# A change to a kernel

A Trainium2 kernel in raw Bass. Each change is traced through the code before it is run; then its result is given, and at the end why.

## The inputs

From the reference program:

~~~python
kernel_name = 'mk_perceiver_d1_seqx_r4_b6d09a'
~~~

The reference program's inputs, by name, type and shape:

~~~text
x: float32 [1, 128, 512]
ctx_2048: float32 [1, 12544, 512]
L0_xattn_Wq: float32 [512, 2048]
L0_xattn_Wk: float32 [512, 2048]
L0_xattn_Wv: float32 [512, 2048]
L0_xattn_Wo: float32 [2048, 512]
L0_attn_log_decay: float32 [16]
L0_attn_Wq: float32 [512, 512]
L0_attn_Wk: float32 [512, 512]
L0_attn_Wv: float32 [512, 512]
L0_attn_Wo: float32 [512, 512]
L0_attn_Wg1: float32 [512, 32]
L0_attn_Wg2: float32 [32, 512]
L0_attn_norm_w: float32 [512]
L0_ffn_w1: float32 [2048, 512]
L0_ffn_b1: float32 [2048]
L0_ffn_ln_g: float32 [2048]
L0_ffn_ln_b: float32 [2048]
L0_ffn_w2: float32 [512, 2048]
L0_ffn_b2: float32 [512]
~~~

## The kernel

This version passes the check below. Parts that the changes do not touch are left out, as marked.

~~~python
from contextlib import ExitStack
import concourse.bass as bass
from concourse import mybir
P = 128
D = 512
KC = D // P
H = 16
HD = 128
SKV = 12544
CT = 7
CW = CT * P
NCH = SKV // CW
NU = NCH * H
PIECES = H
CHW = KC * CW + CT * D
PW = CHW // PIECES
QW = 4 * PW
F = 2048
AH = 16
AHD = D // AH
WP = 16
LAG = 2
PREP = 12
ABS0 = PREP
W0 = ABS0 + 2 * WP + 13
FIN = NU - H
EPS = 1e-5
CTX_SCALE = 4.0
Q_SCALE = 16.0
P_SCALE = 2.0 ** 15
EXP_SCALE = float(HD) ** -0.5 / (CTX_SCALE * Q_SCALE)
BIG = 1e30
MAGIC = 1.5 * 2.0 ** 23
ALU = mybir.AluOpType
ACT = mybir.ActivationFunctionType
# ... lines 36 to 38 left out
AX = mybir.AxisListType
ds = bass.ds
def perceiver_layer(nc, x_d, ctx_d, qk_d, vo_d, aw_d, wg1_d, wg2_d, w12_d, ld_d, normw_d, b1_d,
                    lng_d, lnb_d, b2_d, ident_d, diff_d, mask_d, out_d):
    es = ExitStack()
    with es:
        def sb(name, cols, dt=F32):
            return es.enter_context(nc.sbuf_tensor(name, [P, cols], dt))
        def pb(name, cols):
            return es.enter_context(nc.psum_tensor(name, [P, cols], F32))
        def sem(name):
            return es.enter_context(nc.semaphore(name))
# ... lines 51 to 53 left out
        raw = sb("raw", 2 * QW)
        prob = sb("prob", CW)
        pp = sb("pp", 2 * CW, F16)
        pt = sb("pt", 2 * 2 * CW, F16)
        tern = sb("tern", 2 * WP * D, BF16)
# ... lines 59 to 62 left out
        identb = sb("identb", P, BF16)
        xin = sb("xin", D)
        x1 = sb("x1", D)
        x2 = sb("x2", D)
# ... lines 67 to 75 left out
        rl = sb("rl", 1)
        wabs = sb("wabs", 2 * WP)
        wsc = sb("wsc", 8)
        st = sb("st", 64)
# ... lines 80 to 82 left out
        QLO = H * D
        CPAR = 2 * CHW
        CLO = CHW
        NAT = KC * CW
        ring_qk = tern[:, :].bitcast(F32)
        SL = 2 * D
        ring_vo = ctxbuf
        aw_q = ctxbuf[:, 4 * SL:4 * SL + KC * D]
        aw_k, aw_v, aw_o = (ctxbuf[:, CHW + n * KC * D:CHW + (n + 1) * KC * D] for n in range(3))
        decay = raw[:, 0:AH * P]
        b1b = qbuf[:, 0:F]
        lngb = qbuf[:, F:2 * F]
        lnbb = qbuf[:, 2 * F:3 * F]
        b2b = qbuf[:, 3 * F:3 * F + D]
        nwb = qbuf[:, 3 * F + D:3 * F + 2 * D]
        xt = x2
        un = sb("un", D)
        ut = sb("ut", D)
        ot = sb("ot", P)
        qt = sb("qt", HD)
        mhalf = sb("mhalf", AH)
        def slot(k, n=1):
            return acc[:, k * D:(k + n) * D]
        ps_s = pb("ps_s", 1024)
        ps_t = pb("ps_t", 1024)
        ps_u = pb("ps_u", 512)
        ps_a = pb("ps_a", 512)
        ps_b = pb("ps_b", 512)
        ps_c = pb("ps_c", 512)
        in_x = sem("in_x")
        in_const = sem("in_const")
        in_qk = [sem(f"in_qk{k}") for k in range(4)]
        in_vo = [sem(f"in_vo{k}") for k in range(4)]
        in_ctx0 = [sem(f"in_ctx0{k}") for k in range(4)]
        in_ctx = sem("in_ctx")
        sp_step = sem("sp_step")
        in_pt = sem("in_pt")
        in_w = [sem(f"in_w{k}") for k in range(2)]
        in_wq = [sem(f"in_wq{k}") for k in range(2)]
        in_aw = sem("in_aw")
        in_aw2 = [sem(f"in_aw2{n}") for n in range(3)]
        in_bc = sem("in_bc")
        zeroed = sem("zeroed")
        dve = sem("dve")
        lnx = sem("lnx")
        lna = sem("lna")
        ydone = sem("ydone")
        ytp = sem("ytp")
        ytc = sem("ytc")
# ... lines 132 to 178 left out
        f_sq = sem("f_sq")
        f_q = sem("f_q")
# ... lines 181 to 184 left out
        h_exp = sem("h_exp")
        h_silu = sem("h_silu")
        h_gelu = sem("h_gelu")
        h_norm = sem("h_norm")
        h_sq = sem("h_sq")
        f2_q = sem("f2_q")
        f2_tp = sem("f2_tp")
        f2_tc = sem("f2_tc")
# ... lines 193 to 197 left out
        def _(sp):
# ... lines 199 to 202 left out
            for k in range(2):
                sp.dma_start(raw[:, k * QW:(k + 1) * QW], ctx_d[k]).then_inc(in_ctx0[k], 16)
            for k in range(2, 4):
                sp.dma_start(ring_qk[:, k * SL:(k + 1) * SL], qk_d[k]).then_inc(in_qk[k], 16)
            for n in range(2, 4):
                sp.wait_ge(ctx_lo, 4 * (n - 1))
                sp.dma_start(raw[:, (n % 2) * QW:(n % 2 + 1) * QW], ctx_d[n]).then_inc(in_ctx0[n], 16)
            sp.dma_start(diff[:, :], diff_d).then_inc(in_const, 16)
            sp.dma_start(mask[:, :], mask_d).then_inc(in_const, 16)
# ... lines 212 to 214 left out
            for n in range(4, 6):
                sp.wait_ge(ctx_lo, 4 * (n - 1))
                if n > 4:
                    sp.wait_ge(in_ctx, 16)
                sp.dma_start(raw[:, (n % 2) * QW:(n % 2 + 1) * QW], ctx_d[n]).then_inc(in_ctx, 16)
            def prob_t(j, free=True):
                sp.wait_ge(lo_done, j + 1)
                sp.sem_inc(sp_step, 1)
                if free:
                    sp.wait_ge(u_done, j - 1)
                    sp.sem_inc(sp_step, 1)
                at = (j % 2) * 2 * CW
                sp.dma_start_transpose(pt[:, ds(at, 2 * CW)].rearrange("p (t q) -> p t q", q=P),
                                       pp[:, :]).then_inc(in_pt, 16)
            def load_ctx(i, k):
                sp.wait_ge(ctx_lo, i + PIECES + 1)
                sp.wait_ge(in_ctx, 4 * (i - 3) + 32)
                sp.dma_start(raw[:, k * QW:(k + 1) * QW], ctx_d[(i + 21) // 4]).then_inc(in_ctx, 16)
            prob_t(0, False)
            prob_t(1, False)
            for lo, hi in ((0, 7), (7, 11), (11, 25)):
                with sp.Fori(lo, hi) as g:
                    for k in range(8):
# ... lines 238 to 241 left out
                        if lo == 7:
                            n = i - (W0 - 1)
                            for q in range(2):
                                sp.wait_ge(in_w[q], 16 * (WP + 1))
                            sp.wait_ge(w_quant, n + (1 if k == 0 else 0))
                            sp.dma_start(wst[:, (k % 2) * D:(k % 2 + 1) * D], w12_d[n]).then_inc(in_wq[k % 2], 16)
            with sp.Fori(NU - 24, FIN) as i:
# ... lines 249 to 263 left out
            for dst, src, n in ((nwb, normw_d, D), (b1b, b1_d, F), (lngb, lng_d, F), (lnbb, lnb_d, F), (b2b, b2_d, D)):
                sp.dma_start(dst, src.rearrange("(o n) -> o n", o=1).to_broadcast([P, n])).then_inc(in_bc, 16)
            sp.wait_ge(res, 1)
            sp.dma_start(out_d, slot(15)).then_inc(stored, 16)
            sp.wait_ge(stored, 16)
        @block.gpsimd
        def _(pool):
            nc.gpsimd.memset(acc[:, :], 0.0).then_inc(acc_done, 1)
            nc.gpsimd.memset(nmax[:, 0:H], BIG).then_inc(zeroed, 1)
            nc.gpsimd.memset(mx[:, 1:2], 0.0).then_inc(q_lo, 1)
            nc.gpsimd.memset(lsum[:, 0:H], 0.0).then_inc(zeroed, 1)
            nc.gpsimd.memset(mhalf[:, :], -0.5).then_inc(zeroed, 1)
            pool.wait_ge(zeroed, 3)
            def rsqrt_guess(n, out, var, w):
                pool.wait_ge(lnx, n)
                nc.gpsimd.tensor_tensor(out, var, mhalf[:, 0:w], ALU.pow).then_inc(lna, 1)
            rsqrt_guess(1, st[:, 9:10], st[:, 8:9], 1)
            pool.wait_ge(w_sum, 1)
            nc.gpsimd.partition_all_reduce(wsc[:, 2:4], wsc[:, 0:2], P, bass.bass_isa.ReduceOp.add).then_inc(w_all, 1)
            rsqrt_guess(2, st[:, 9:10], st[:, 8:9], 1)
            rsqrt_guess(3, ms[:, 2 * AH:3 * AH], ms[:, AH:2 * AH], AH)
            for n in range(4, 8):
                rsqrt_guess(n, st[:, 9:10], st[:, 8:9], 1)
        @block.scalar
        def _(act):
            for k in range(2):
                act.dma_start(wst[:, k * D:(k + 1) * D], w12_d[k]).then_inc(in_w[k], 16)
            act.wait_ge(ytp, 1)
            nc.scalar.activation(xt[:, :], ps_t[:, 0:D], ACT.Copy).then_inc(ytc, 1)
            def q_copy(h):
                act.wait_ge(q_mm, h + 1)
                nc.scalar.activation(qt[:, :], ps_a[:, 0:HD], ACT.Copy).then_inc(q_cp, 1)
            def q_hi_part(h, k, load):
                act.wait_ge(qk_mm, h + 1)
                nc.scalar.activation(q16[:, ds(h * D, D)], ps_b[:, :], ACT.Copy, scale=Q_SCALE).then_inc(q_hi, 1)
                if load:
                    act.dma_start(ring_qk[:, k * SL:(k + 1) * SL], qk_d[h + 4]).then_inc(in_qk[k], 16)
            def exp_unit(u, first=False):
                act.wait_ge(nm_done, u + 1)
                if not first:
                    act.wait_ge(lo_done, u)
                nc.scalar.activation(prob[:, :], ps_s[:, 0:CW], ACT.Exp, bias=nmax[:, ds(u + H, 1)], scale=EXP_SCALE,
                                     accum_out=rsum[:, ds(u, 1)]).then_inc(exp_done, 1)
                nc.scalar.activation(alpha[:, ds(u, 1)], nmax[:, ds(u, 1)], ACT.Exp, bias=nmax[:, ds(u + H, 1)],
                                     scale=-1.0).then_inc(al_done, 1)
                act.wait_ge(exp_done, u + 1)
                if not first:
                    act.wait_ge(in_pt, 16 * u)
                nc.scalar.activation(pp[:, 0:CW], prob[:, :], ACT.Copy, scale=P_SCALE).then_inc(hi_done, 1)
            def split_hi(i):
                h = i % H
                act.wait_ge(in_ctx, 16 * (i // 4) + 16)
                nc.scalar.activation(c16[:, ds(((i // H + 1) % 2) * CPAR + h * PW, PW)],
                                     raw[:, ds((h % 8) * PW, PW)], ACT.Copy, scale=CTX_SCALE).then_inc(ctx_hi, 1)
            def main_unit(i):
                act.wait_ge(u_done, i)
                split_hi(i)
                exp_unit(i + LAG)
# ... lines 322 to 324 left out
            for n in range(4):
                act.wait_ge(in_ctx0[n], 16)
                nc.scalar.activation(c16[:, n * QW:(n + 1) * QW], raw[:, (n % 2) * QW:(n % 2 + 1) * QW], ACT.Copy,
                                     scale=CTX_SCALE).then_inc(ctx_hi, 4)
                if n == 1:
                    for h in range(2, 4):
# ... lines 331 to 335 left out
            def prep_group(g, load):
                for k in range(4):
                    i = 4 * g + k
                    q_copy(i + 4)
                    exp_unit(i + LAG)
                    q_hi_part(i + 4, k, load)
                    split_hi(i)
# ... lines 343 to 345 left out
            with act.Fori(0, WP) as g:
                for k in range(2):
# ... lines 348 to 350 left out
                    nc.scalar.activation(un[:, :], wst[:, k * D:(k + 1) * D], ACT.Abs,
                                         accum_out=wabs[:, ds(n, 1)]).then_inc(w_abs, 1)
                    act.wait_ge(w_abs, n + 1)
                    act.dma_start(wst[:, k * D:(k + 1) * D], w12_d[(n + 2) % (2 * WP)]).then_inc(in_w[k], 16)
            with act.Fori(ABS0 + 2 * WP, FIN) as i:
                main_unit(i)
# ... lines 357 to 360 left out
            def u_copy(h):
                act.wait_ge(ut_mm, h + 1)
                nc.scalar.activation(ut[:, :], ps_a[:, :], ACT.Copy).then_inc(ut_cp, 1)
            with act.Fori(0, H - 2 * LAG) as f:
                u_copy(f)
# ... lines 366 to 368 left out
            act.wait_ge(out_mm, H)
            nc.scalar.activation(x1[:, :], ps_c[:, :], ACT.Copy).then_inc(x1_done, 1)
            act.wait_ge(ytp, 2)
            nc.scalar.activation(slot(1), ps_t[:, 0:D], ACT.Copy).then_inc(ytc, 1)
            act.wait_ge(p_mm, 1)
            nc.scalar.activation(g1t[0:AHD, :], ps_a[0:AHD, 0:P], ACT.Copy).then_inc(g1_cp, 1)
            for n, src in enumerate((ps_s[:, 0:D], ps_s[:, D:2 * D])):
                act.wait_ge(p_mm, n + 2)
                nc.scalar.activation(slot(3 + 2 * n), src, ACT.Silu).then_inc(a_silu, 1)
            act.wait_ge(p_mm, 4)
            nc.scalar.activation(slot(12), ps_b[:, :], ACT.Tanh, scale=0.5).then_inc(a_exp, 1)
            act.wait_ge(p_mm, 5)
            nc.scalar.activation(slot(7), ps_a[:, :], ACT.Silu).then_inc(a_silu, 1)
            act.wait_ge(at_mm, 1)
            nc.scalar.activation(slot(1), ps_t[:, 0:D], ACT.Copy).then_inc(at_cp, 1)
            act.wait_ge(ap_mm, 1)
            nc.scalar.activation(x2[:, :], ps_c[:, :], ACT.Copy).then_inc(x2_done, 1)
            act.wait_ge(ydone, 3)
            nc.scalar.activation(slot(1), slot(0), ACT.Square, accum_out=st[:, 16:17]).then_inc(f_sq, 1)
            act.wait_ge(f_tp, 1)
            nc.scalar.activation(prob[:, :].bitcast(BF16)[:, 0:D], ps_a[:, 0:D // 2].bitcast(BF16), ACT.Copy).then_inc(f_tc, 1)
            for n in range(4):
                act.wait_ge(h_done, n + 1)
                nc.scalar.activation(slot(8 + n), slot(n), ACT.Silu).then_inc(h_silu, 1)
            for n in range(4):
                act.wait_ge(h_silu, n + 1)
                nc.scalar.activation(slot(4 + n), slot(8 + n), ACT.Gelu).then_inc(h_gelu, 1)
            for n in range(4):
                act.wait_ge(h_norm, n + 1)
                nc.scalar.activation(slot(8 + n), slot(n), ACT.Square, accum_out=st[:, 20 + n:21 + n]).then_inc(h_sq, 1)
            for n in range(2):
                act.wait_ge(f2_tp, n + 1)
                nc.scalar.activation(prob[:, :].bitcast(BF16)[:, 0:2 * D] if n == 0 else raw[:, 0:D].bitcast(BF16),
                                     ps_t[:, n * D:(n + 1) * D].bitcast(BF16), ACT.Copy).then_inc(f2_tc, 1)
        @block.vector
        def _(v):
            chain = [0]
            def link(ins):
                chain[0] += 1
                ins.then_inc(dve, 1)
                v.wait_ge(dve, chain[0])
            guesses = [0]
            def refine(r, var, tmp):
                guesses[0] += 1
                v.wait_ge(lna, guesses[0])
                link(nc.vector.tensor_tensor(tmp, r, r, ALU.mult))
                link(nc.vector.tensor_tensor(tmp, tmp, var, ALU.mult))
                link(nc.vector.tensor_scalar(tmp, tmp, -0.5, 1.5, ALU.mult, ALU.add))
                link(nc.vector.tensor_tensor(r, r, tmp, ALU.mult))
            def layer_norm(src, dst):
                link(nc.vector.bn_stats(st[:, 0:6], src))
                link(nc.vector.bn_aggr(st[:, 6:8], st[:, 0:6]))
                nc.vector.tensor_scalar(st[:, 8:9], st[:, 7:8], EPS, None, ALU.add).then_inc(lnx, 1)
                refine(st[:, 9:10], st[:, 8:9], st[:, 10:11])
                nc.vector.tensor_scalar(dst, src, st[:, 6:7], st[:, 9:10], ALU.subtract, ALU.mult).then_inc(ydone, 1)
            v.wait_ge(in_x, 32)
            link(nc.vector.tensor_copy(identb[:, :], ident[:, :]))
            layer_norm(xin[:, :], x1[:, :])
            def q_lo_part(h):
                v.wait_ge(q_hi, h + 1)
                nc.vector.scalar_tensor_tensor(q16[:, ds(h * D + QLO, D)], ps_b[:, :], Q_SCALE, q16[:, ds(h * D, D)],
                                               ALU.mult, ALU.subtract).then_inc(q_lo, 1)
            def max_unit(u):
                v.wait_ge(s_done, u + 1)
                nc.vector.reduce_max(mx[:, 0:1], ps_s[:, 0:CW], AX.X).then_inc(mx_done, 1)
                v.wait_ge(mx_done, u + 1)
                nc.vector.scalar_tensor_tensor(nmax[:, ds(u + H, 1)], mx[:, 0:1], -EXP_SCALE, nmax[:, ds(u, 1)],
                                               ALU.mult, ALU.min).then_inc(nm_done, 1)
            def lo_unit(u):
                v.wait_ge(hi_done, u + 1)
                nc.vector.scalar_tensor_tensor(pp[:, CW:2 * CW], prob[:, :], P_SCALE, pp[:, 0:CW], ALU.mult,
                                               ALU.subtract).then_inc(lo_done, 1)
            def split_lo(i):
                h = i % H
                par = ((i // H + 1) % 2) * CPAR
                v.wait_ge(ctx_hi, i + PIECES + 1)
                nc.vector.scalar_tensor_tensor(c16[:, ds(par + CLO + h * PW, PW)], raw[:, ds((h % 8) * PW, PW)],
                                               CTX_SCALE, c16[:, ds(par + h * PW, PW)], ALU.mult,
                                               ALU.subtract).then_inc(ctx_lo, 1)
            def acc_unit(i):
                h = i % H
                v.wait_ge(al_done, i + 1)
                nc.vector.scalar_tensor_tensor(lsum[:, ds(i + H, 1)], lsum[:, ds(i, 1)], alpha[:, ds(i, 1)],
                                               rsum[:, ds(i, 1)], ALU.mult, ALU.add).then_inc(l_done, 1)
                v.wait_ge(u_done, i + 1)
                nc.vector.scalar_tensor_tensor(acc[:, ds(h * D, D)], acc[:, ds(h * D, D)], alpha[:, ds(i, 1)],
                                               ps_u[:, :], ALU.mult, ALU.add).then_inc(acc_done, 1)
            def main_unit(i):
                split_lo(i)
                max_unit(i + LAG)
                lo_unit(i + LAG)
                acc_unit(i)
            for h in range(2):
                q_lo_part(h)
            for n in range(4):
                v.wait_ge(ctx_hi, 4 * (n + 1))
                nc.vector.scalar_tensor_tensor(c16[:, CLO + n * QW:CLO + (n + 1) * QW],
                                               raw[:, (n % 2) * QW:(n % 2 + 1) * QW], CTX_SCALE,
                                               c16[:, n * QW:(n + 1) * QW], ALU.mult, ALU.subtract).then_inc(ctx_lo, 4)
                if n == 1:
                    for h in range(2, 4):
# ... lines 470 to 482 left out
            with v.Fori(PREP, W0 - 12) as i:
                main_unit(i)
            v.wait_ge(w_abs, 2 * WP)
            nc.vector.tensor_reduce(wsc[:, 0:2], wabs[:, :].rearrange("p (m n) -> p m n", m=2), AX.X,
                                    ALU.add).then_inc(w_sum, 1)
            nc.vector.memset(mx[:, 1:2], 0.0).then_inc(w_quant, 1)
            with v.Fori(W0 - 12, W0 - 8) as i:
# ... lines 490 to 495 left out
            for m in range(2):
                with v.Fori(0, WP // 2) as g:
                    for k in range(2):
                        n = 2 * g + (m * WP + k)
                        main_unit(n + W0)
                        piece = wst[:, k * D:(k + 1) * D]
                        v.wait_ge(in_wq[k], 16 * g + 16 * (1 + m * WP // 2))
                        nc.vector.tensor_scalar(piece, piece, wsc[:, 4 + m:5 + m], MAGIC, ALU.mult,
                                                ALU.add).then_inc(w_step, 1)
                        v.wait_ge(w_step, 2 * n + 1)
                        nc.vector.tensor_scalar(piece, piece, -MAGIC, 1.0, ALU.add, ALU.min).then_inc(w_step, 1)
                        v.wait_ge(w_step, 2 * n + 2)
                        nc.vector.tensor_scalar(tern[:, ds(n * D, D)], piece, -1.0, None, ALU.max).then_inc(w_quant, 1)
            with v.Fori(W0 + 2 * WP, FIN) as i:
                main_unit(i)
# ... lines 511 to 521 left out
            def norm_head(f):
                v.wait_ge(l_done, f + (FIN + 1))
                nc.vector.reciprocal(rl[:, :], lsum[:, ds(f + NU, 1)]).then_inc(rl_done, 1)
                v.wait_ge(rl_done, f + 1)
                v.wait_ge(acc_done, f + (FIN + 2))
                nc.vector.tensor_scalar(un[:, :], acc[:, ds(f * D, D)], rl[:, 0:1], 1.0 / (P_SCALE * CTX_SCALE), ALU.mult,
                                        ALU.mult).then_inc(un_done, 1)
            def o_copy(f):
                v.wait_ge(o_mm, f + 1)
                nc.vector.tensor_copy(ot[:, :], ps_b[:, 0:P]).then_inc(o_cp, 1)
# ... lines 532 to 550 left out
            for j in range(4):
                v.wait_ge(sc_mm, j + 1)
                src = (ps_s[:, 0:D], ps_s[:, D:2 * D], ps_t[:, 0:D], ps_t[:, D:2 * D])[j]
                nc.vector.tensor_tensor(slot(8 + j), src, decay[:, j * D:(j + 1) * D], ALU.mult).then_inc(sc_dec, 1)
            v.wait_ge(a_exp, 1)
            v.wait_ge(ao_mm, 1)
            link(nc.vector.scalar_tensor_tensor(slot(13), slot(12), 1.0, ps_u[:, :], ALU.add, ALU.mult))
            link(nc.vector.tensor_tensor(slot(14), slot(13), slot(13), ALU.mult))
            link(nc.vector.tensor_reduce(ms[:, 0:AH], slot(14).rearrange("p (h e) -> p h e", h=AH), AX.X, ALU.add))
            nc.vector.tensor_scalar(ms[:, AH:2 * AH], ms[:, 0:AH], 0.25 / AHD, EPS, ALU.mult, ALU.add).then_inc(lnx, 1)
            v.wait_ge(in_bc, 16 * 5)
            nc.vector.scalar_tensor_tensor(slot(13), slot(13), 0.5, nwb, ALU.mult, ALU.mult)
            refine(ms[:, 2 * AH:3 * AH], ms[:, AH:2 * AH], ms[:, 0:AH])
            nc.vector.tensor_tensor(slot(14).rearrange("p (h e) -> p h e", h=AH),
                                    slot(13).rearrange("p (h e) -> p h e", h=AH),
                                    ms[:, 2 * AH:3 * AH].rearrange("p (h o) -> p h o", o=1).to_broadcast([P, AH, AHD]),
                                    ALU.mult).then_inc(an_done, 1)
            v.wait_ge(x2_done, 1)
            layer_norm(x2[:, :], slot(0))
            def row_scale(y, w):
                refine(st[:, 9:10], st[:, 8:9], st[:, 10:11])
                link(nc.vector.tensor_reduce(st[:, 17:18], y, AX.X, ALU.max, apply_absolute_value=True))
                link(nc.vector.tensor_scalar(st[:, 17:18], st[:, 17:18], st[:, 9:10], 1e-5, ALU.mult, ALU.max))
                link(nc.vector.reciprocal(st[:, 18:19], st[:, 17:18]))
                link(nc.vector.tensor_scalar(st[:, 18:19], st[:, 18:19], 127.0, None, ALU.mult))
                link(nc.vector.tensor_scalar(st[:, 19:20], st[:, 17:18], 1.0 / 127.0, wsc[:, 6 + w:7 + w], ALU.mult,
                                             ALU.mult))
            v.wait_ge(f_sq, 1)
            nc.vector.tensor_scalar(st[:, 8:9], st[:, 16:17], 1.0 / D, EPS, ALU.mult, ALU.add).then_inc(lnx, 1)
            v.wait_ge(ydone, 3)
            row_scale(slot(0), 0)
            link(nc.vector.tensor_scalar(slot(1), slot(0), st[:, 9:10], st[:, 18:19], ALU.mult, ALU.mult))
            link(nc.vector.tensor_scalar(slot(1), slot(1), MAGIC, MAGIC + 127.0, ALU.add, ALU.min))
            nc.vector.tensor_scalar(slot(2)[:, 0:D // 2].bitcast(BF16), slot(1), MAGIC - 128.0, MAGIC, ALU.max,
                                    ALU.subtract).then_inc(f_q, 1)
            for n in range(4):
                v.wait_ge(h_mm, n + 1)
                src = (ps_s[:, 0:D], ps_s[:, D:2 * D], ps_t[:, 0:D], ps_t[:, D:2 * D])[n]
                nc.vector.scalar_tensor_tensor(slot(n), src, st[:, 19:20], b1b[:, n * D:(n + 1) * D], ALU.mult,
                                               ALU.add).then_inc(h_done, 1)
            for n in range(4):
                v.wait_ge(h_gelu, n + 1)
                link(nc.vector.bn_stats(st[:, 24 + 6 * n:30 + 6 * n], slot(4 + n)))
            link(nc.vector.bn_aggr(st[:, 6:8], st[:, 24:48]))
            nc.vector.tensor_scalar(st[:, 8:9], st[:, 7:8], EPS, None, ALU.add).then_inc(lnx, 1)
            refine(st[:, 9:10], st[:, 8:9], st[:, 10:11])
            for n in range(4):
                link(nc.vector.tensor_scalar(slot(n), slot(4 + n), st[:, 6:7], st[:, 9:10], ALU.subtract, ALU.mult))
                link(nc.vector.tensor_tensor(slot(n), slot(n), lngb[:, n * D:(n + 1) * D], ALU.mult))
                nc.vector.tensor_tensor(slot(n), slot(n), lnbb[:, n * D:(n + 1) * D], ALU.add).then_inc(h_norm, 1)
            v.wait_ge(h_norm, 4)
            v.wait_ge(h_sq, 4)
            link(nc.vector.tensor_reduce(st[:, 16:17], st[:, 20:24], AX.X, ALU.add))
            nc.vector.tensor_scalar(st[:, 8:9], st[:, 16:17], 1.0 / F, EPS, ALU.mult, ALU.add).then_inc(lnx, 1)
            row_scale(slot(0, 4), 1)
            for n in range(2):
                a = slot(2 * n, 2)
                link(nc.vector.tensor_scalar(a, a, st[:, 9:10], st[:, 18:19], ALU.mult, ALU.mult))
                link(nc.vector.tensor_scalar(a, a, MAGIC, MAGIC + 127.0, ALU.add, ALU.min))
                nc.vector.tensor_scalar(slot(8 + n).bitcast(BF16), a, MAGIC - 128.0, MAGIC, ALU.max,
                                        ALU.subtract).then_inc(f2_q, 1)
            link(nc.vector.tensor_tensor(slot(14), x2[:, :], b2b, ALU.add))
            v.wait_ge(f2_mm, 1)
            nc.vector.scalar_tensor_tensor(slot(15), ps_c[:, :], st[:, 19:20], slot(14), ALU.mult,
                                           ALU.add).then_inc(res, 1)
        @block.tensor
        def _(pe):
            mm = nc.tensor.matmul
            def transposes(dst, src, n, idn):
                for k in range(n):
                    last = nc.tensor.transpose(dst[:, k * P:(k + 1) * P], src[:, k * P:(k + 1) * P], idn[:, :])
                return last
            pe.wait_ge(ydone, 1)
            transposes(ps_t, x1, KC, ident).then_inc(ytp, 1)
            pe.wait_ge(ytc, 1)
            def q_head(h, k):
                w = ring_qk[:, k * SL:(k + 1) * SL]
                pe.wait_ge(in_qk[k], 4 * (h - k) + 16)
                for c in range(KC):
                    last = mm(ps_a[:, 0:HD], w[:, c * HD:(c + 1) * HD], xt[:, c * P:(c + 1) * P], start=(c == 0),
                              stop=(c == KC - 1))
                last.then_inc(q_mm, 1)
            def q_prime(h, k):
                w = ring_qk[:, k * SL:(k + 1) * SL]
                pe.wait_ge(q_cp, h + 1)
                pe.wait_ge(q_lo, h + 1)
                for c in range(KC):
                    last = mm(ps_b[:, c * P:(c + 1) * P], w[:, D + c * P:D + (c + 1) * P], qt[:, :], start=True,
                              stop=True)
                last.then_inc(qk_mm, 1)
            def scores(u, first=False):
                if not first:
                    pe.wait_ge(exp_done, u)
# ... lines 644 to 695 left out
            mm(ps_c[:, :], ident[:, :], xin[:, :], start=True, stop=False, skip_group_check=True)
            def finish(f, k, unit=None, last_scores=None):
                w = ring_vo[:, k * SL:(k + 1) * SL]
                pe.wait_ge(un_done, f + 1)
                transposes(ps_a, un, KC, ident).then_inc(ut_mm, 1)
                if unit is not None:
                    values(unit, range(4))
                pe.wait_ge(in_vo[k], 4 * (f - k) + 16)
                pe.wait_ge(ut_cp, f + 1)
                for c in range(KC):
                    last = mm(ps_b[:, 0:HD], w[:, c * HD:(c + 1) * HD], ut[:, c * P:(c + 1) * P], start=(c == 0),
                              stop=(c == KC - 1))
                last.then_inc(o_mm, 1)
                if unit is not None:
                    values(unit, range(4, CT))
                pe.wait_ge(o_cp, f + 1)
                mm(ps_c[:, :], ot[:, :], w[:, D:2 * D], start=False, stop=False, skip_group_check=True).then_inc(out_mm, 1)
            with pe.Fori(0, 3) as g:
                for k in range(4):
                    f = 4 * g + k
                    scores(f + (FIN + 2 * LAG))
                    finish(f, k, f + (FIN + LAG))
            for k in range(4):
                f = H - 4 + k
                finish(f, k, f + FIN + LAG if f < H - LAG else None)
            pe.wait_ge(ydone, 2)
            transposes(ps_t, acc, KC, ident).then_inc(ytp, 1)
            pe.wait_ge(ytc, 2)
            yt = slot(1)
            for c in range(KC):
                last = mm(ps_a[0:AHD, 0:P], wg1[:, c * AHD:(c + 1) * AHD], yt[:, c * P:(c + 1) * P], start=(c == 0),
                          stop=(c == KC - 1))
            last.then_inc(p_mm, 1)
            for n, (w, s) in enumerate(((aw_q, in_aw), (aw_k, in_aw2[0]))):
                pe.wait_ge(s, 16)
                for e in range(KC):
                    for c in range(KC):
                        last = mm(ps_s[:, n * D + e * P:n * D + (e + 1) * P], w[:, c * D + e * P:c * D + (e + 1) * P],
                                  yt[:, c * P:(c + 1) * P], start=(c == 0), stop=(c == KC - 1))
                last.then_inc(p_mm, 1)
            pe.wait_ge(g1_cp, 1)
            mm(ps_b[:, :], g1t[0:AHD, :], wg2[0:AHD, :], start=True, stop=True).then_inc(p_mm, 1)
            pe.wait_ge(in_aw2[1], 16)
            for c in range(KC):
# ... lines 740 to 743 left out
            for j in range(4):
                dst = (ps_s, ps_s, ps_t, ps_t)[j]
                for e in range(4):
                    last = mm(dst[:, (j % 2) * D + e * P:(j % 2) * D + (e + 1) * P],
                              slot(5)[AHD * j:AHD * (j + 1), e * P:(e + 1) * P],
                              slot(3)[AHD * j:AHD * (j + 1), e * P:(e + 1) * P], start=True, stop=True)
                last.then_inc(sc_mm, 1)
            pe.wait_ge(a_silu, 3)
            for j in range(4):
                pe.wait_ge(sc_dec, j + 1)
                for e in range(4):
                    h = 4 * e + j
                    last = mm(ps_u[:, h * AHD:(h + 1) * AHD], slot(8 + j)[:, e * P:(e + 1) * P],
                              slot(7)[:, h * AHD:(h + 1) * AHD], start=True, stop=True)
            last.then_inc(ao_mm, 1)
            mm(ps_c[:, :], ident[:, :], x1[:, :], start=True, stop=False)
            pe.wait_ge(an_done, 1)
            transposes(ps_t, slot(14), KC, ident).then_inc(at_mm, 1)
            pe.wait_ge(at_cp, 1)
            pe.wait_ge(in_aw2[2], 16)
            for c in range(KC):
                last = mm(ps_c[:, :], slot(1)[:, c * P:(c + 1) * P], aw_o[:, c * D:(c + 1) * D], start=False,
                          stop=(c == KC - 1))
            last.then_inc(ap_mm, 1)
            pe.wait_ge(f_q, 1)
            transposes(ps_a[:, 0:D // 2].bitcast(BF16), slot(2)[:, 0:D // 2].bitcast(BF16), KC, identb).then_inc(f_tp, 1)
            pe.wait_ge(f_tc, 1)
            pe.wait_ge(w_quant, 2 * WP + 1)
            rows_t = prob[:, :].bitcast(BF16)
            for n in range(4):
                for c in range(KC):
                    dst = (ps_s, ps_s, ps_t, ps_t)[n]
                    last = mm(dst[:, (n % 2) * D:(n % 2 + 1) * D], rows_t[:, c * P:(c + 1) * P],
                              tern[:, c * F + n * D:c * F + (n + 1) * D], start=(c == 0), stop=(c == KC - 1))
                last.then_inc(h_mm, 1)
            for n in range(2):
                pe.wait_ge(f2_q, n + 1)
                transposes(ps_t[:, n * D:(n + 1) * D].bitcast(BF16), slot(8 + n).bitcast(BF16), 8,
                           identb).then_inc(f2_tp, 1)
            for n in range(2):
                pe.wait_ge(f2_tc, n + 1)
                ht = prob[:, :].bitcast(BF16) if n == 0 else raw[:, 0:D].bitcast(BF16)
                for k in range(8):
                    c = 8 * n + k
                    last = mm(ps_c[:, :], ht[:, k * P:(k + 1) * P], tern[:, WP * D + c * D:WP * D + (c + 1) * D],
                              start=(c == 0), stop=(c == WP - 1))
            last.then_inc(f2_mm, 1)
def kernel(x, ctx_2048, L0_xattn_Wq, L0_xattn_Wk, L0_xattn_Wv, L0_xattn_Wo, L0_attn_log_decay, L0_attn_Wq,
           L0_attn_Wk, L0_attn_Wv, L0_attn_Wo, L0_attn_Wg1, L0_attn_Wg2, L0_attn_norm_w, L0_ffn_w1, L0_ffn_b1,
           L0_ffn_ln_g, L0_ffn_ln_b, L0_ffn_w2, L0_ffn_b2):
    import numpy as np
    import concourse.bacc as bacc
    from concourse.bass_utils import run_bass_kernel_spmd
    def rows(w):
        n, m = w.shape[0] // P, w.shape[1]
        return w.reshape(n, P, m).transpose(1, 0, 2).reshape(P, n * m)
    ctx = np.asarray(ctx_2048).reshape(NCH, CT, P, D)
    ctx_t = ctx.reshape(NCH, CW, KC, P).transpose(0, 3, 2, 1).reshape(NCH, P, KC * CW)
    ctx_n = ctx.transpose(0, 2, 1, 3).reshape(NCH, P, CT * D)
    packed = np.concatenate([ctx_t, ctx_n], axis=2).reshape(NCH, P, 4, QW).transpose(0, 2, 1, 3)
    def heads(w):
        return np.asarray(w).reshape(KC, P, H, HD).transpose(2, 1, 0, 3).reshape(H, P, KC * HD)
    wk_t = np.asarray(L0_xattn_Wk).T.reshape(H, HD, D)
    wo = np.asarray(L0_xattn_Wo).reshape(H, HD, D)
    s, t = np.arange(P)[:, None], np.arange(P)[None, :]
    w1 = rows(np.asarray(L0_ffn_w1).T).reshape(P, WP, D).transpose(1, 0, 2)
    w2 = np.asarray(L0_ffn_w2).T.reshape(WP, P, D)
    arrays = {
        "x": np.asarray(x).reshape(P, D),
        "ctx": packed.reshape(NCH * 4, P, QW),
        "qk": np.concatenate([heads(L0_xattn_Wq), wk_t], axis=2),
        "vo": np.concatenate([heads(L0_xattn_Wv), wo], axis=2),
        "aw": np.stack([rows(np.asarray(w)) for w in (L0_attn_Wq, L0_attn_Wk, L0_attn_Wv, L0_attn_Wo)]),
        "wg1": rows(np.asarray(L0_attn_Wg1)),
        "wg2": np.asarray(L0_attn_Wg2),
        "w12": np.concatenate([w1, w2], axis=0),
        "ld": np.asarray(L0_attn_log_decay),
        "normw": np.asarray(L0_attn_norm_w),
        "b1": np.asarray(L0_ffn_b1),
        "lng": np.asarray(L0_ffn_ln_g),
        "lnb": np.asarray(L0_ffn_ln_b),
        "b2": np.asarray(L0_ffn_b2),
        "ident": np.eye(P, dtype=np.float32),
        "diff": np.maximum(t - s, 0).astype(np.float32),
        "mask": (t >= s).astype(np.float32),
    }
    nc = bacc.Bacc("TRN2", target_bir_lowering=False, num_devices=1)
    ins, args = {}, []
    for name, a in arrays.items():
        a = np.ascontiguousarray(a)
        ins[f"in_{name}"] = a
        args.append(nc.dram_tensor(f"in_{name}", a.shape, mybir.dt.from_np(a.dtype), kind="ExternalInput").ap())
    out = nc.dram_tensor("out", [P, D], F32, kind="ExternalOutput").ap()
    perceiver_layer(nc, *args, out)
    r = run_bass_kernel_spmd(nc, [ins], core_ids=[0])
    return r.results[0]["out"].reshape(1, P, D)
~~~

## The check

Each version is built for the chip and then run in the instruction-level simulator with its race detector on. The run must end, and the outputs must be finite and agree with the reference within bounds. A version can fail by a data race, a semaphore race, a deadlock, NaN or inf, wrong values, a read of memory that it has not written, or a refusal by the build. The simulator fills memory that was never written with NaN and refuses most reads of bytes that still belong to an earlier tile. The race detector takes semaphore waits and drains, with what follows from them, as order. Queue order serves between TensorE's matmuls and transposes, except in the row-tile case below; on another engine it does not order a compute instruction's write after an earlier compute instruction's read, whatever the distance. It also counts as data races, when nothing orders them, two engines on one PSUM bank and 32-partition quadrant, reads included; two matmuls from different row tiles of one tiling mode into one bank and quadrant; and two Pool instructions in which different Q7 cores both read or both write the same 16 partitions, the cores being counted from each operand's start partition. A wait on an engine's compute instruction covers its earlier compute instructions. Most reads of SBUF or PSUM bytes last written under another tensor's name are refused, padding included.

## Change 1, to the kernel above

~~~diff
--- before.py
+++ after.py
@@ -103,12 +103,16 @@
         mhalf = sb("mhalf", AH)
         def slot(k, n=1):
             return acc[:, k * D:(k + n) * D]
+        def h_rows_t(n):
+            return prob[:, n * D // 2:(n + 1) * D // 2].bitcast(BF16) if n < 3 else raw[:, 0:D // 2].bitcast(BF16)
         ps_s = pb("ps_s", 1024)
         ps_t = pb("ps_t", 1024)
         ps_u = pb("ps_u", 512)
         ps_a = pb("ps_a", 512)
         ps_b = pb("ps_b", 512)
         ps_c = pb("ps_c", 512)
+        def h_turned(n):
+            return (ps_t, ps_s)[n // 2][:, (n % 2) * D:(n % 2) * D + D // 2].bitcast(BF16)
         in_x = sem("in_x")
         in_const = sem("in_const")
         in_qk = [sem(f"in_qk{k}") for k in range(4)]
@@ -283,7 +287,8 @@
             rsqrt_guess(2, st[:, 9:10], st[:, 8:9], 1)
             rsqrt_guess(3, ms[:, 2 * AH:3 * AH], ms[:, AH:2 * AH], AH)
             for n in range(4, 8):
-                rsqrt_guess(n, st[:, 9:10], st[:, 8:9], 1)
+                k = 9 if n % 2 == 0 else 13
+                rsqrt_guess(n, st[:, k:k + 1], st[:, k - 1:k], 1)
         @block.scalar
         def _(act):
             for k in range(2):
@@ -379,27 +384,30 @@
             nc.scalar.activation(slot(12), ps_b[:, :], ACT.Tanh, scale=0.5).then_inc(a_exp, 1)
             act.wait_ge(p_mm, 5)
             nc.scalar.activation(slot(7), ps_a[:, :], ACT.Silu).then_inc(a_silu, 1)
+            nc.scalar.activation(rl[0:1, :], mhalf[0:1, 0:1], ACT.Gelu)
             act.wait_ge(at_mm, 1)
             nc.scalar.activation(slot(1), ps_t[:, 0:D], ACT.Copy).then_inc(at_cp, 1)
             act.wait_ge(ap_mm, 1)
             nc.scalar.activation(x2[:, :], ps_c[:, :], ACT.Copy).then_inc(x2_done, 1)
-            act.wait_ge(ydone, 3)
-            nc.scalar.activation(slot(1), slot(0), ACT.Square, accum_out=st[:, 16:17]).then_inc(f_sq, 1)
             act.wait_ge(f_tp, 1)
             nc.scalar.activation(prob[:, :].bitcast(BF16)[:, 0:D], ps_a[:, 0:D // 2].bitcast(BF16), ACT.Copy).then_inc(f_tc, 1)
-            for n in range(4):
+            def h_tanh(n):
                 act.wait_ge(h_done, n + 1)
-                nc.scalar.activation(slot(8 + n), slot(n), ACT.Silu).then_inc(h_silu, 1)
+                nc.scalar.activation(slot(8 + n), slot(n), ACT.Tanh, scale=0.5).then_inc(h_exp, 1)
+            h_tanh(0)
+            h_tanh(1)
             for n in range(4):
                 act.wait_ge(h_silu, n + 1)
-                nc.scalar.activation(slot(4 + n), slot(8 + n), ACT.Gelu).then_inc(h_gelu, 1)
+                nc.scalar.activation(slot(4 + n), slot(8 + n), ACT.Gelu, scale=0.5).then_inc(h_gelu, 1)
+                if n < 2:
+                    h_tanh(n + 2)
             for n in range(4):
                 act.wait_ge(h_norm, n + 1)
                 nc.scalar.activation(slot(8 + n), slot(n), ACT.Square, accum_out=st[:, 20 + n:21 + n]).then_inc(h_sq, 1)
-            for n in range(2):
+            for n in range(4):
                 act.wait_ge(f2_tp, n + 1)
-                nc.scalar.activation(prob[:, :].bitcast(BF16)[:, 0:2 * D] if n == 0 else raw[:, 0:D].bitcast(BF16),
-                                     ps_t[:, n * D:(n + 1) * D].bitcast(BF16), ACT.Copy).then_inc(f2_tc, 1)
+                nc.scalar.activation(h_rows_t(n), h_turned(n),
+                                     ACT.Copy).then_inc(f2_tc, 1)
         @block.vector
         def _(v):
             chain = [0]
@@ -411,8 +419,11 @@
             def refine(r, var, tmp):
                 guesses[0] += 1
                 v.wait_ge(lna, guesses[0])
-                link(nc.vector.tensor_tensor(tmp, r, r, ALU.mult))
-                link(nc.vector.tensor_tensor(tmp, tmp, var, ALU.mult))
+                if var.shape[1] == 1:
+                    link(nc.vector.scalar_tensor_tensor(tmp, r, var, r, ALU.mult, ALU.mult))
+                else:
+                    link(nc.vector.tensor_tensor(tmp, r, r, ALU.mult))
+                    link(nc.vector.tensor_tensor(tmp, tmp, var, ALU.mult))
                 link(nc.vector.tensor_scalar(tmp, tmp, -0.5, 1.5, ALU.mult, ALU.add))
                 link(nc.vector.tensor_tensor(r, r, tmp, ALU.mult))
             def layer_norm(src, dst):
@@ -566,49 +577,79 @@
                                     ms[:, 2 * AH:3 * AH].rearrange("p (h o) -> p h o", o=1).to_broadcast([P, AH, AHD]),
                                     ALU.mult).then_inc(an_done, 1)
             v.wait_ge(x2_done, 1)
-            layer_norm(x2[:, :], slot(0))
-            def row_scale(y, w):
-                refine(st[:, 9:10], st[:, 8:9], st[:, 10:11])
-                link(nc.vector.tensor_reduce(st[:, 17:18], y, AX.X, ALU.max, apply_absolute_value=True))
-                link(nc.vector.tensor_scalar(st[:, 17:18], st[:, 17:18], st[:, 9:10], 1e-5, ALU.mult, ALU.max))
+            def row_factors(w, both):
+                refine(st[:, 13:14], st[:, 12:13], st[:, 10:11])
+                if both:
+                    link(nc.vector.tensor_tensor(st[:, 14:15], st[:, 9:10], st[:, 13:14], ALU.mult))
+                f = st[:, 14:15] if both else st[:, 13:14]
+                link(nc.vector.tensor_scalar(st[:, 17:18], st[:, 17:18], f, 1e-5, ALU.mult, ALU.max))
                 link(nc.vector.reciprocal(st[:, 18:19], st[:, 17:18]))
-                link(nc.vector.tensor_scalar(st[:, 18:19], st[:, 18:19], 127.0, None, ALU.mult))
+                link(nc.vector.tensor_scalar(st[:, 18:19], st[:, 18:19], 127.0, f, ALU.mult, ALU.mult))
+            def to_8_bits(y, dst, ready):
+                link(nc.vector.tensor_scalar(y, y, st[:, 18:19], MAGIC, ALU.mult, ALU.add))
+                link(nc.vector.tensor_scalar(y, y, MAGIC + 127.0, MAGIC - 128.0, ALU.min, ALU.max))
+                nc.vector.tensor_scalar(dst, y, -MAGIC, None, ALU.add).then_inc(ready, 1)
+            def back_factor(w):
                 link(nc.vector.tensor_scalar(st[:, 19:20], st[:, 17:18], 1.0 / 127.0, wsc[:, 6 + w:7 + w], ALU.mult,
                                              ALU.mult))
-            v.wait_ge(f_sq, 1)
-            nc.vector.tensor_scalar(st[:, 8:9], st[:, 16:17], 1.0 / D, EPS, ALU.mult, ALU.add).then_inc(lnx, 1)
-            v.wait_ge(ydone, 3)
-            row_scale(slot(0), 0)
-            link(nc.vector.tensor_scalar(slot(1), slot(0), st[:, 9:10], st[:, 18:19], ALU.mult, ALU.mult))
-            link(nc.vector.tensor_scalar(slot(1), slot(1), MAGIC, MAGIC + 127.0, ALU.add, ALU.min))
-            nc.vector.tensor_scalar(slot(2)[:, 0:D // 2].bitcast(BF16), slot(1), MAGIC - 128.0, MAGIC, ALU.max,
-                                    ALU.subtract).then_inc(f_q, 1)
-            for n in range(4):
+            y = slot(0)
+            link(nc.vector.bn_stats(st[:, 0:6], x2[:, :]))
+            link(nc.vector.bn_aggr(st[:, 6:8], st[:, 0:6]))
+            nc.vector.tensor_scalar(st[:, 8:9], st[:, 7:8], EPS, None, ALU.add).then_inc(lnx, 1)
+            link(nc.vector.tensor_scalar(y, x2[:, :], st[:, 6:7], None, ALU.subtract))
+            refine(st[:, 9:10], st[:, 8:9], st[:, 10:11])
+            link(nc.vector.scalar_tensor_tensor(st[:, 12:13], st[:, 9:10], st[:, 7:8], st[:, 9:10], ALU.mult, ALU.mult))
+            nc.vector.tensor_scalar(st[:, 12:13], st[:, 12:13], EPS, None, ALU.add).then_inc(lnx, 1)
+            link(nc.vector.tensor_reduce(st[:, 17:18], y, AX.X, ALU.max, apply_absolute_value=True))
+            row_factors(0, True)
+            to_8_bits(y, slot(2)[:, 0:D // 2].bitcast(BF16), f_q)
+            back_factor(0)
+            def h_in(n):
                 v.wait_ge(h_mm, n + 1)
                 src = (ps_s[:, 0:D], ps_s[:, D:2 * D], ps_t[:, 0:D], ps_t[:, D:2 * D])[n]
                 nc.vector.scalar_tensor_tensor(slot(n), src, st[:, 19:20], b1b[:, n * D:(n + 1) * D], ALU.mult,
                                                ALU.add).then_inc(h_done, 1)
-            for n in range(4):
+            def h_silu_of(n):
+                v.wait_ge(h_exp, n + 1)
+                nc.vector.scalar_tensor_tensor(slot(8 + n), slot(8 + n), 1.0, slot(n), ALU.add,
+                                               ALU.mult).then_inc(h_silu, 1)
+            def h_stats(n):
                 v.wait_ge(h_gelu, n + 1)
                 link(nc.vector.bn_stats(st[:, 24 + 6 * n:30 + 6 * n], slot(4 + n)))
+            h_in(0)
+            h_in(1)
+            h_silu_of(0)
+            h_in(2)
+            h_silu_of(1)
+            h_stats(0)
+            h_in(3)
+            h_silu_of(2)
+            h_stats(1)
+            h_silu_of(3)
+            h_stats(2)
+            h_stats(3)
             link(nc.vector.bn_aggr(st[:, 6:8], st[:, 24:48]))
             nc.vector.tensor_scalar(st[:, 8:9], st[:, 7:8], EPS, None, ALU.add).then_inc(lnx, 1)
+            for n in range(4):
+                last = nc.vector.scalar_tensor_tensor(slot(n), slot(4 + n), st[:, 6:7], lngb[:, n * D:(n + 1) * D],
+                                                      ALU.subtract, ALU.mult)
+            link(last)
             refine(st[:, 9:10], st[:, 8:9], st[:, 10:11])
             for n in range(4):
-                link(nc.vector.tensor_scalar(slot(n), slot(4 + n), st[:, 6:7], st[:, 9:10], ALU.subtract, ALU.mult))
-                link(nc.vector.tensor_tensor(slot(n), slot(n), lngb[:, n * D:(n + 1) * D], ALU.mult))
-                nc.vector.tensor_tensor(slot(n), slot(n), lnbb[:, n * D:(n + 1) * D], ALU.add).then_inc(h_norm, 1)
-            v.wait_ge(h_norm, 4)
+                nc.vector.scalar_tensor_tensor(slot(n), slot(n), st[:, 9:10], lnbb[:, n * D:(n + 1) * D], ALU.mult,
+                                               ALU.add).then_inc(h_norm, 1)
+            v.wait_ge(h_norm, 2)
+            nc.vector.tensor_reduce(st[:, 48:49], slot(0, 2), AX.X, ALU.max, apply_absolute_value=True)
             v.wait_ge(h_sq, 4)
             link(nc.vector.tensor_reduce(st[:, 16:17], st[:, 20:24], AX.X, ALU.add))
-            nc.vector.tensor_scalar(st[:, 8:9], st[:, 16:17], 1.0 / F, EPS, ALU.mult, ALU.add).then_inc(lnx, 1)
-            row_scale(slot(0, 4), 1)
-            for n in range(2):
-                a = slot(2 * n, 2)
-                link(nc.vector.tensor_scalar(a, a, st[:, 9:10], st[:, 18:19], ALU.mult, ALU.mult))
-                link(nc.vector.tensor_scalar(a, a, MAGIC, MAGIC + 127.0, ALU.add, ALU.min))
-                nc.vector.tensor_scalar(slot(8 + n).bitcast(BF16), a, MAGIC - 128.0, MAGIC, ALU.max,
-                                        ALU.subtract).then_inc(f2_q, 1)
+            nc.vector.tensor_scalar(st[:, 12:13], st[:, 16:17], 1.0 / F, EPS, ALU.mult, ALU.add).then_inc(lnx, 1)
+            v.wait_ge(h_norm, 4)
+            link(nc.vector.tensor_reduce(st[:, 49:50], slot(2, 2), AX.X, ALU.max, apply_absolute_value=True))
+            link(nc.vector.tensor_tensor(st[:, 17:18], st[:, 48:49], st[:, 49:50], ALU.max))
+            row_factors(1, False)
+            for n in range(4):
+                to_8_bits(slot(n), slot(12 + n // 2)[:, (n % 2) * D // 2:(n % 2 + 1) * D // 2].bitcast(BF16), f2_q)
+            back_factor(1)
             link(nc.vector.tensor_tensor(slot(14), x2[:, :], b2b, ALU.add))
             v.wait_ge(f2_mm, 1)
             nc.vector.scalar_tensor_tensor(slot(15), ps_c[:, :], st[:, 19:20], slot(14), ALU.mult,
@@ -718,6 +759,10 @@
             for k in range(4):
                 f = H - 4 + k
                 finish(f, k, f + FIN + LAG if f < H - LAG else None)
+            def keep_warm(n):
+                for _ in range(n):
+                    mm(ps_s[:, 0:D], identb[:, :], tern[:, 0:D], start=True, stop=True)
+            keep_warm(14)
             pe.wait_ge(ydone, 2)
             transposes(ps_t, acc, KC, ident).then_inc(ytp, 1)
             pe.wait_ge(ytc, 2)
@@ -757,6 +802,7 @@
                               slot(7)[:, h * AHD:(h + 1) * AHD], start=True, stop=True)
             last.then_inc(ao_mm, 1)
             mm(ps_c[:, :], ident[:, :], x1[:, :], start=True, stop=False)
+            keep_warm(16)
             pe.wait_ge(an_done, 1)
             transposes(ps_t, slot(14), KC, ident).then_inc(at_mm, 1)
             pe.wait_ge(at_cp, 1)
@@ -765,6 +811,14 @@
                 last = mm(ps_c[:, :], slot(1)[:, c * P:(c + 1) * P], aw_o[:, c * D:(c + 1) * D], start=False,
                           stop=(c == KC - 1))
             last.then_inc(ap_mm, 1)
+            def second(n):
+                pe.wait_ge(f2_tc, n + 1)
+                for k in range(4):
+                    c = 4 * n + k
+                    last = mm(ps_c[:, :], h_rows_t(n)[:, k * P:(k + 1) * P], tern[:, WP * D + c * D:WP * D + (c + 1) * D],
+                              start=(c == 0), stop=(c == WP - 1), skip_group_check=True)
+                return last
+            keep_warm(28)
             pe.wait_ge(f_q, 1)
             transposes(ps_a[:, 0:D // 2].bitcast(BF16), slot(2)[:, 0:D // 2].bitcast(BF16), KC, identb).then_inc(f_tp, 1)
             pe.wait_ge(f_tc, 1)
@@ -776,17 +830,15 @@
                     last = mm(dst[:, (n % 2) * D:(n % 2 + 1) * D], rows_t[:, c * P:(c + 1) * P],
                               tern[:, c * F + n * D:c * F + (n + 1) * D], start=(c == 0), stop=(c == KC - 1))
                 last.then_inc(h_mm, 1)
-            for n in range(2):
+            pe.wait_ge(h_norm, 1)
+            keep_warm(24)
+            for n in range(4):
                 pe.wait_ge(f2_q, n + 1)
-                transposes(ps_t[:, n * D:(n + 1) * D].bitcast(BF16), slot(8 + n).bitcast(BF16), 8,
-                           identb).then_inc(f2_tp, 1)
-            for n in range(2):
-                pe.wait_ge(f2_tc, n + 1)
-                ht = prob[:, :].bitcast(BF16) if n == 0 else raw[:, 0:D].bitcast(BF16)
-                for k in range(8):
-                    c = 8 * n + k
-                    last = mm(ps_c[:, :], ht[:, k * P:(k + 1) * P], tern[:, WP * D + c * D:WP * D + (c + 1) * D],
-                              start=(c == 0), stop=(c == WP - 1))
+                src = slot(12 + n // 2)[:, (n % 2) * D // 2:(n % 2 + 1) * D // 2].bitcast(BF16)
+                transposes(h_turned(n), src, 4, identb).then_inc(f2_tp, 1)
+                if n:
+                    second(n - 1)
+            last = second(3)
             last.then_inc(f2_mm, 1)
 def kernel(x, ctx_2048, L0_xattn_Wq, L0_xattn_Wk, L0_xattn_Wv, L0_xattn_Wo, L0_attn_log_decay, L0_attn_Wq,
            L0_attn_Wk, L0_attn_Wv, L0_attn_Wo, L0_attn_Wg1, L0_attn_Wg2, L0_attn_norm_w, L0_ffn_w1, L0_ffn_b1,
~~~

### Trace

1. The hunks in order.
- `h_rows_t(n)`: prob f32 columns 0:256, 256:512, 512:768, then raw 0:256. `h_turned(n)`: ps_t banks 0 and 1, then ps_s banks 0 and 1, 256 f32 columns each.
- Pool: guesses 4 to 7 alternate between st 8→9 and st 12→13.
- ACT: a Gelu on `rl[0:1]`; the `ydone` 3 wait and f_sq Square removed; Silu becomes Tanh plus `h_exp`; four f2_tc copies.
- DVE: `refine` fuses two ops; layer norm, row scale and quantising rewritten; h stages interleaved; st 12 to 14, 48 and 49 used; f2 rows go to slots 12 and 13.
- PE: `keep_warm` 14, 16, 28 and 24 into ps_s bank 0; `second(n)` into ps_c; four transposes.

2. Pool guesses against DVE refines. The `lnx` increments come in this order: x, y, ms, then st8, st12, st8, st12. The Pool loop gives n=4: 8→9, n=5: 12→13, n=6: 8→9, n=7: 12→13. The refines run st9, st13, st9, st13 as guesses 4 to 7, so each matches. Could Pool at n=7 overwrite st13 while DVE still reads it from n=5? Those reads are linked before `lnx` reaches 7, and Pool waits for 7. During n=7, DVE touches st48, 49 and 17, which are disjoint columns. The st12 rewrite follows Pool's n=5 read through `lna` 5.

3. `refine`: `scalar_tensor_tensor(tmp, r, var, r, mult, mult)` gives r·var·r with a [P,1] scalar; ms has width 16 and keeps the two-op path. The operands are SBUF and legal for VectorE.

4. The warm Gelu writes `rl[0:1]` and reads `mhalf`. Who orders the Pool memset of mhalf before ACT? Pool waits `zeroed` 3 before any `lna`; DVE waits `lna`, then `ydone`, PE `ytp`, and ACT waits `ytp`. Could it collide with `norm_head` reading rl? PE waits un_done 16 in `finish` before the projections, and ACT has waited `p_mm` 5. No printed line touches rl later.

5. Removed `ydone` 3. The printed waits that needed it, one in ACT and one in DVE, are both removed. PE uses only 1 and 2. `f_sq` has neither waiter nor incrementer left in print.

6. First quantising. `bn_stats` and `bn_aggr` are linked; st8 goes to Pool; y = x2 − mean is linked into slot 0. PE's earlier read of slot 0 (`ytp` 2) precedes ap_mm and x2_done. st12 = r9·var·r9 is linked, then EPS is added with `lnx`. The mean of y is zero, so var·r² equals the mean square that f_sq used to give. f = r9·r13 in st14 is linked, then st17 = max(absmax·f, 1e-5) and st18 = 127·f/st17. y·st18 + MAGIC rounds to an integer, both clamps are applied to the magic-shifted number, and −MAGIC follows: the same value as before. `back_factor(0)` links st19 before `h_in`, and that link also covers the read of y before `h_in(0)` overwrites slot 0.

7. The h interleave, looked at for a deadlock.
- ACT runs tanh0, tanh1, gelu0, tanh2, gelu1, tanh3, gelu2, gelu3.
- DVE runs in0, in1, silu0, in2, silu1, stats0, in3, silu2, stats1, silu3, stats2, stats3.
- stats0 needs gelu0, which needs silu0: earlier. silu2 needs tanh2, which sits behind gelu0 and h_done 3: both available. silu3 needs tanh3, behind gelu1 (silu1) and h_done 4 (in3). No cycle appears, and each semaphore has one incrementing engine.
- Values: (tanh(h/2)+1)·h is twice silu, and Gelu has scale 0.5. That is right.
- Ordering: silu_n's read of slot n, written by DVE itself, follows h_done, ACT, h_exp.

8. Second layer norm. Four products write slot n over earlier reads; ACT's tanh reads are covered by h_gelu 4, and DVE's own reads by links. `link(last)` waits on the fourth and covers the first three. After refine, slot·r + lnb increments h_norm: (g−mean)·lng·r + lnb, as before. ACT's Square writes slot 8+n; the earlier Gelu read on that queue is ordered through h_gelu, DVE, h_norm.

9. Reduction. st48 is unlinked at issue. Is it ready for the max with st49? Two linked DVE instructions follow it and their waits cover it. `h_norm` 2 covers slots 0 and 1, and 4 covers 2 and 3. st16 uses st20 to 23 after h_sq 4. In-place `to_8_bits(slot(n))` follows h_sq 4, so ACT's reads are over. Destinations are slot 12 columns 0:256 and 256:512, then slot 13 likewise; this avoids slots 8 to 11, which Square wrote. Earlier readers of 12 and 13 are DVE instructions with links after them.

10. `keep_warm(14)` writes ps_s bank 0. Could ACT's last Exp or DVE's last max still be reading it? Parts of `scores` and `values` are left out, but `un_done` 16 is waited; norm_head waits l_done NU, which needs al_done NU, issued after the last Exp, and max precedes that. tern[:,0:512] was written by DVE before norm_head, so it is initialised and ordered, and identb comes before `ydone` 1.

11. The other three. At 16, PE has waited sc_dec 4, so DVE is off ps_s; ACT's Silu reads precede, since slot 8+j depends on the score matmuls. At 28, nothing else uses ps_s and the later h matmul restarts with start=True. At 24, `h_norm` 1 comes after every `h_in`, covering DVE's reads of all four banks. The open ps_c sum at 16 is in another bank; the Trainium skill's PSUM page states that a first matmul clears bits of its own bank and quadrants only.

12. The tail pipeline. PE: n=0 transposes to ps_t bank 0; n=1 to bank 1, then second(0) after f2_tc 1; n=2 to ps_s bank 0, then second(1); n=3 to ps_s bank 1, second(2), second(3). ACT reads each bank after f2_tp n+1, and PE never writes that bank again. h_rows_t(0) overwrites rows_t in prob, whose PE reads finished before f2_tp 1. raw 0:256 held decay, read by DVE long before f2_q 4. c runs 0 to 15, start at 0 and stop at 15, with ps_c previously read by ACT before x2_done. Widths: 512 bf16 per transpose source and destination, unit step and even.

13. Weighing. No step left an open fault. The riskiest new access is `keep_warm(24)` on ps_s bank 0 right after DVE's `h_in`, closed by `pe.wait_ge(h_norm, 1)`; next is the first keep_warm, closed by the un_done chain. Rounding differences from the reassociated factors should be small. The forecast is a pass.

Verdict before the run: it passes the check (chance of passing: 85 in 100).

### Result

The version passed the check.

## Why change 1 passed

A near version failed with a data race:

~~~text
PsumBankConflict: PSUM bank conflict (core 0): PE WRITE(ps_t) and the earlier Activation READ(ps_t) both use PSUM bank 2, partitions 0-31, and nothing orders them: the earlier instruction is Activation instruction #1036 and engine PE is only synchronized with Activation instructions through #1035.
Prior Instruction I-1334 : ACT Activation wait:S[f2_tp]>=1 out=[dt.bfloat16@prob_set:[[1792, 128], [1, 512]]] in=[dt.bfloat16@ps_t_set:[[2048, 128], [1, 512]], 0, 1, 0] func=ActivationFunctionType.Copy  update:S[f2_tc]++1
[cut]
~~~

From that version to this one:

~~~diff
--- before.py
+++ after.py
@@ -112,4 +112,6 @@
         ps_b = pb("ps_b", 512)
         ps_c = pb("ps_c", 512)
+        def h_turned(n):
+            return (ps_t, ps_s)[n // 2][:, (n % 2) * D:(n % 2) * D + D // 2].bitcast(BF16)
         in_x = sem("in_x")
         in_const = sem("in_const")
@@ -405,5 +407,5 @@
             for n in range(4):
                 act.wait_ge(f2_tp, n + 1)
-                nc.scalar.activation(h_rows_t(n), ps_t[:, n * D // 2:(n + 1) * D // 2].bitcast(BF16),
+                nc.scalar.activation(h_rows_t(n), h_turned(n),
                                      ACT.Copy).then_inc(f2_tc, 1)
         @block.vector
@@ -834,5 +836,5 @@
                 pe.wait_ge(f2_q, n + 1)
                 src = slot(12 + n // 2)[:, (n % 2) * D // 2:(n % 2 + 1) * D // 2].bitcast(BF16)
-                transposes(ps_t[:, n * D // 2:(n + 1) * D // 2].bitcast(BF16), src, 4, identb).then_inc(f2_tp, 1)
+                transposes(h_turned(n), src, 4, identb).then_inc(f2_tp, 1)
                 if n:
                     second(n - 1)
~~~

The easiest place to break is the overlapped tail: PE issues `transposes(h_turned(n), src, 4, identb)` for n=1 before `second(0)` waits `f2_tc` 1, so ACT may still be copying block 0. What keeps it right is `(ps_t, ps_s)[n // 2][:, (n % 2) * D:(n % 2) * D + D // 2]`: each block starts a bank of its own, in ps_t for n=0 and 1 and in ps_s for n=2 and 3.

The near version used `ps_t[:, n * D // 2:(n + 1) * D // 2]`. A bank holds 512 fp32 columns, so n=0 (0:256) and n=1 (256:512) shared one. The message reports exactly that: ACT's read of ps_t under `f2_tp` 1 and a PE write both in bank 2, with PE synchronized only one Activation instruction short. The PE instruction is cut from the message; it must be from the n=1 transposes, since in the near version only they write that bank after `f2_tp` 1, and they come before the `f2_tc` 1 wait.

The rule, from the check and the PSUM skill page, goes by bank and 32-partition quadrant, not address, so disjoint columns do not help. The page reports such pairings raising `PSUM_COLLISION` on trn2; this near version was not run there. Reuse of ps_s is safe after `pe.wait_ge(h_norm, 1)`, which follows every `h_in`.

The trace in hindsight. The forecast was right. Step 12 decided it: it set each transpose in its own bank and noted that PE issues the n=1 transpose before the `f2_tc` 1 wait. Step 10 noted that parts of `scores` and `values` are left out and argued from the `un_done` chain instead; the pass settles its doubt for the simulator only. Step 13 ranked `keep_warm(24)` as the riskiest access, closed by `h_norm` 1; the near run's fault lay instead in the layout of the tail transposes.

To carry over. When a change splits a PSUM transfer into smaller pieces so that PE writes one while ACT copies another, place the pieces by 2 KiB bank and check which wait precedes each PE write; disjoint columns of one bank still conflict.
